# A change to a kernel

A Trainium2 kernel in Tile for eight cores. Each change is traced through the code before it is run; then its result is given, and at the end why.

## The inputs

From the reference program:

~~~python
kernel_name = 'mk_prb_d1_jaxref_r4_2107a5'
_drawn_inputs = setup_float32
def setup_float32(seed: int=0):
    np.random.seed(seed)
    _w = jnp.asarray
    def _L0_attn_setup():
        import jax, jax.numpy as jnp
        import numpy as np
        DIM = 256
        HEADS = 16
        HEAD_DIM = DIM // HEADS
        DECAY = 0.95
        EPS = 1e-05
        def _decay_mask(S, dtype):
            idx = jnp.arange(S)
            diff = (idx[:, None] - idx[None, :]).astype(jnp.float32)
            mask = jnp.where(diff >= 0, jnp.exp(diff * np.log(DECAY)), 0.0)
            return mask.astype(dtype)
        key = jax.random.key(0)
        ks = jax.random.split(key, 11)
        B, S, D = (2, 512, DIM)
        s = 1.0 / np.sqrt(D)
        inp = {'x': jax.random.normal(ks[0], (B, S, D), dtype=jnp.float32), 'Wq': jax.random.normal(ks[1], (D, D), dtype=jnp.float32) * s, 'bq': jnp.zeros((D,), jnp.float32), 'Wk': jax.random.normal(ks[2], (D, D), dtype=jnp.float32) * s, 'bk': jnp.zeros((D,), jnp.float32), 'Wv': jax.random.normal(ks[3], (D, D), dtype=jnp.float32) * s, 'bv': jnp.zeros((D,), jnp.float32), 'Wo': jax.random.normal(ks[4], (D, D), dtype=jnp.float32) * s, 'bo': jnp.zeros((D,), jnp.float32), 'gamma': jnp.ones((D,), jnp.float32), 'beta': jnp.zeros((D,), jnp.float32)}
        return inp
    _L0_attn_in = _L0_attn_setup()
    def _L0_ffn_setup():
        import jax, jax.numpy as jnp
        import numpy as np
        NUM_EXPERTS = 8
        EXPERT_CAPACITY = 2.0
        key = jax.random.key(0)
        k1, k2, k3, k4 = jax.random.split(key, 4)
        B, T, C, H, E = (4, 1024, 256, 1024, NUM_EXPERTS)
        x = jax.random.normal(k1, (B, T, C), jnp.float32)
        gate_w = jax.random.normal(k2, (C, E), jnp.float32) * 0.02
        w1 = jax.random.normal(k3, (E, C, H), jnp.float32) * 0.02
        w2 = jax.random.normal(k4, (E, H, C), jnp.float32) * 0.02
        return {'x': x, 'gate_w': gate_w, 'w1': w1, 'w2': w2}
    _L0_ffn_in = _L0_ffn_setup()
    _d = {'L0_attn_x': _L0_attn_in['x'], 'L0_attn_Wq': _L0_attn_in['Wq'], 'L0_attn_bq': _L0_attn_in['bq'], 'L0_attn_Wk': _L0_attn_in['Wk'], 'L0_attn_bk': _L0_attn_in['bk'], 'L0_attn_Wv': _L0_attn_in['Wv'], 'L0_attn_bv': _L0_attn_in['bv'], 'L0_attn_Wo': _L0_attn_in['Wo'], 'L0_attn_bo': _L0_attn_in['bo'], 'L0_attn_gamma': _L0_attn_in['gamma'], 'L0_attn_beta': _L0_attn_in['beta'], 'L0_ffn_gate_w': _L0_ffn_in['gate_w'], 'L0_ffn_w1': _L0_ffn_in['w1'], 'L0_ffn_w2': _L0_ffn_in['w2']}
    _x0 = _d['L0_attn_x']
    _d['L0_attn_x'] = jax.random.normal(jax.random.fold_in(jax.random.key(0), 1), (32, 512, 256), dtype=_x0.dtype)
    del _x0
    return _d
def setup_float32(seed=0):
    import zlib
    import numpy as np
    out = dict(_drawn_inputs(seed))
    spreads = {'L0_attn_bq': (0.0, 0.1),
     'L0_attn_bk': (0.0, 0.1),
     'L0_attn_bv': (0.0, 0.1),
     'L0_attn_bo': (0.0, 0.8),
     'L0_attn_gamma': (1.0, 0.2),
     'L0_attn_beta': (0.0, 0.1)}
    factors = {'L0_ffn_gate_w': 3.37, 'L0_ffn_w1': 2.975, 'L0_ffn_w2': 2.904}
    for name, (base, spread) in spreads.items():
        noise = np.random.default_rng([zlib.crc32(name.encode()), seed]).standard_normal(out[name].shape)
        drawn = base * np.exp(spread * noise) if base else spread * noise
        out[name] = jnp.asarray(drawn.astype(out[name].dtype))
    for name, factor in factors.items():
        out[name] = (out[name] * factor).astype(out[name].dtype)
    return out
def setup_inputs():
    return {k: jnp.asarray(v).astype(jnp.bfloat16) for k, v in setup_float32(0).items()}
~~~

## The kernel

This version passes the check below.

~~~python
import numpy as np
import concourse.bass as bass
from concourse import mybir
from concourse.libnrt import (
    PhysicalAddress,
    get_dma_mask_from_physical,
    logical_to_physical_core_id,
)
FP32 = mybir.dt.float32
BF16 = mybir.dt.bfloat16
FP16 = mybir.dt.float16
U16 = mybir.dt.uint16
U32 = mybir.dt.uint32
ALU = mybir.AluOpType
ACTF = mybir.ActivationFunctionType
AX = mybir.AxisListType
B = 4
S = 512
D = 256
E = 8
HID = 1024
DECAY = 0.95
EPS = 1e-5
def input_shard_spec():
    return {"L0_attn_x": (("core_a", "core_b", "hbm"), None, None)}
def _constants():
    k = np.arange(128)
    cols = {}
    cols["ident"] = np.eye(128)
    j, i = k[:, None], k[None, :]
    cols["tri"] = np.where(i >= j, DECAY ** (-(j + 1.0)), 0.0)
    blk = (j // 16 == i // 16).astype(np.float64)
    cols["bd"] = blk
    cols["grp"] = blk / 16.0
    cols["l16"] = (j % 16 == i % 16).astype(np.float64)
    cols["gq"] = np.broadcast_to(DECAY ** (i + 1.0), (128, 128))
    cols["rm"] = 2.0 * (j // 16 == np.arange(8)[None, :])
    cols["even"] = ((k // 16) % 2 == 0).astype(np.float64)[:, None]
    cols["odd"] = ((k // 16) % 2 == 1).astype(np.float64)[:, None]
    cols["gk"] = (DECAY ** (127.0 - k))[:, None]
    cols["gj"] = (DECAY ** (-(k + 1.0)))[:, None]
    cols["seg"] = np.where(k % 64 >= 32, 256.0, 0.0)[:, None]
    cols["mhalf"] = np.full((128, 16), -0.5)
    offs, parts, n = {}, [], 0
    for name, a in cols.items():
        offs[name] = (n, n + a.shape[1])
        n += a.shape[1]
        parts.append(a)
    return np.ascontiguousarray(np.concatenate(parts, axis=1).astype(np.float32)), offs
def kernel(tc, ins, outs):
    nc = tc.nc
    out = outs[0]
    x = ins["L0_attn_x"]
    mm = nc.tensor.matmul
    V, A, G, T = nc.vector, nc.scalar, nc.gpsimd, nc.tensor
    table, offs = _constants()
    const_dram = nc.inline_tensor(table, name="kconst")
    from contextlib import ExitStack
    with ExitStack() as es:
        one = es.enter_context(tc.sbuf_pool(name="one", bufs=1))
        wk = es.enter_context(tc.sbuf_pool(name="wk", bufs=2))
        ps = es.enter_context(tc.psum_pool(name="ps", bufs=1))
        dr = es.enter_context(tc.tile_pool(name="dr", bufs=1, space=bass.MemoryType.DRAM))
        recv = dr.tile([B, 7, S, D], BF16, name="recv")
        cc = es.enter_context(tc.collective(replica_groups=[list(range(8))], shared_outs=[recv[:]], sems=5))
        xs = []
        for b in range(B):
            t = one.tile([128, 4, D], BF16, name=f"x{b}")
            nc.sync.dma_start(out=t[:], in_=x[b].rearrange("(c p) d -> p c d", p=128))
            xs.append(t)
        gate = one.tile([128, 2, E], BF16, name="gate")
        nc.sync.dma_start(out=gate[:], in_=ins["L0_ffn_gate_w"].rearrange("(k p) e -> p k e", p=128))
        cst = one.tile([128, table.shape[1]], FP32, name="cst")
        nc.sync.dma_start(out=cst[:], in_=const_dram[:])
        def C(name):
            lo, hi = offs[name]
            return cst[:, lo:hi]
        wq = one.tile([128, 2, D], BF16, name="wq")
        wkv = one.tile([128, 2, 2, D], BF16, name="wkv")
        wo = one.tile([128, 2, D], BF16, name="wo")
        nc.sync.dma_start(out=wq[:], in_=ins["L0_attn_Wq"].rearrange("(k p) d -> p k d", p=128))
        nc.sync.dma_start(out=wkv[:, :, 0, :], in_=ins["L0_attn_Wk"].rearrange("(k p) d -> p k d", p=128))
        nc.sync.dma_start(out=wkv[:, :, 1, :], in_=ins["L0_attn_Wv"].rearrange("(k p) d -> p k d", p=128))
        nc.sync.dma_start(out=wo[:], in_=ins["L0_attn_Wo"].rearrange("(k p) d -> p k d", p=128))
        vec_b = one.tile([128, 5, 2], BF16, name="vec_b")
        for n, key in enumerate(("bq", "bk", "bo", "gamma", "beta")):
            nc.sync.dma_start(out=vec_b[:, n, :], in_=ins["L0_attn_" + key].rearrange("(h p) -> p h", p=128))
        vec = one.tile([128, 5, 2], FP32, name="vec")
        V.tensor_copy(vec[:], vec_b[:])
        bkv = one.tile([128, 2, D], BF16, name="bkv")
        nc.sync.dma_start(out=bkv[:, 0, :], in_=ins["L0_attn_bk"][:].partition_broadcast(128))
        nc.sync.dma_start(out=bkv[:, 1, :], in_=ins["L0_attn_bv"][:].partition_broadcast(128))
        w1 = one.tile([128, E, 2, HID], BF16, name="w1")
        w2 = one.tile([128, E, 8, D], BF16, name="w2")
        for e in range(E):
            nc.sync.dma_start(out=w1[:, e], in_=ins["L0_ffn_w1"][e].rearrange("(k p) h -> p k h", p=128))
            nc.sync.dma_start(out=w2[:, e], in_=ins["L0_ffn_w2"][e].rearrange("(k p) d -> p k d", p=128))
        idb = one.tile([128, 128], BF16, name="idb")
        G.memset(idb[:], 1.0)
        G.affine_select(idb[:], idb[:], [[1, 128]], ALU.is_equal, 0.0, base=0, channel_multiplier=-1)
        warm = one.tile([128, 1], FP32, name="warm")
        V.memset(warm[:], 1.0)
        A.activation(warm[:], warm[:], ACTF.Sqrt)
        eps = one.tile([128, 1], FP32, name="eps")
        V.memset(eps[:], EPS)
        l16 = one.tile([128, 128], FP16, name="l16")
        G.tensor_copy(l16[:], C("l16"))
        tok = one.tile([128, 512], FP16, name="tok")
        G.iota(tok[:], [[1, 512]], base=0, channel_multiplier=0, allow_small_or_imprecise_dtypes=True)
        onesb = one.tile([128, 128], BF16, name="onesb")
        V.memset(onesb[:], 1.0)
        bkm = one.tile([128, 2, 2], FP32, name="bkm")
        V.tensor_scalar(bkm[:, 0, :], vec[:, 1, :], C("even"), None, ALU.mult)
        V.tensor_scalar(bkm[:, 1, :], vec[:, 1, :], C("odd"), None, ALU.mult)
        bkg = one.tile([128, D], FP32, name="bkg")
        V.tensor_scalar(bkg[:], bkv[:, 0, :], C("gk"), None, ALU.mult)
        vp_bufs = []
        for n in range(4):
            t = one.tile([128, 8, 3, 16], BF16, name=f"vp{n}")
            G.memset(t[:], 0.0)
            vp_bufs.append(t)
        def mmtile(shape, dt=FP32, tag="mm", bufs=4):
            return ps.tile(shape, dt, tag=tag, name="mmt", bufs=bufs)
        gs_ps = mmtile([128, E], tag="o", bufs=2)
        for k in range(2):
            mm(gs_ps[:], onesb[:], gate[:, k, :], start=k == 0, stop=k == 1)
        gsum = one.tile([128, E], FP32, name="gsum")
        V.tensor_copy(gsum[:], gs_ps[:])
        st = one.tile([128, 2, 2, B, 6], FP32, name="st")
        mv = one.tile([128, 2, 2, B, 2], FP32, name="mv")
        mvf = mv[:].rearrange("p h s b t -> p (h s b) t")
        sd = one.tile([128, 2, 2, B], FP32, name="sd")
        rstd4 = one.tile([128, 2, 2, B], FP32, name="rstd")
        rstd = rstd4[:].rearrange("p h s b -> p (h s b)")
        nt = one.tile([128, 2, 2, B], FP32, name="nt")
        gp = ps.tile([128, 16, E], FP32, name="gp", tag="o", bufs=2)
        xnT = [None] * B
        for b in range(B):
            tp = mmtile([128, 2, S], BF16)
            for k in range(2):
                for c in range(4):
                    T.transpose(tp[:, k, c * 128:(c + 1) * 128], xs[b][:, c, k * 128:(k + 1) * 128], idb[:])
            for c in range(4):
                sg, hf = c // 2, c % 2
                V.bn_stats(st[:, hf, sg, b, :], xs[b][:, c, :])
            for c in range(4):
                sg, hf = c // 2, c % 2
                V.bn_aggr(mv[:, hf, sg, b, :], st[:, hf, sg, b, :])
            xT = wk.tile([128, 2, S], BF16, name="xT")
            A.copy(xT[:], tp[:])
            A.activation(sd[:, :, :, b], mv[:, :, :, b, 1], ACTF.Sqrt, bias=eps[:])
            r0, n0 = rstd4[:, :, :, b], nt[:, :, :, b]
            V.reciprocal(r0, sd[:, :, :, b])
            V.tensor_tensor(n0, r0, r0, ALU.mult)
            V.scalar_tensor_tensor(n0, mv[:, :, :, b, 1], EPS, n0, ALU.add, ALU.mult)
            V.tensor_scalar(n0, n0, -0.5, 1.5, ALU.mult, ALU.add)
            V.tensor_tensor(r0, r0, n0, ALU.mult)
            for c in range(4):
                sl = (c % 2) * 8 + (c // 2) * 4 + b
                for k in range(2):
                    mm(gp[:, sl, :], xT[:, k, c * 128:(c + 1) * 128], gate[:, k, :], start=k == 0, stop=k == 1)
        def bc(ap, n):
            return ap.unsqueeze(2).to_broadcast([128, 16, n])
        t1 = one.tile([128, 16, E], FP32, name="t1")
        t2 = one.tile([128, 16, E], FP32, name="t2")
        p = one.tile([128, 16, E], FP32, name="p")
        sm = one.tile([128, 16], FP32, name="sm")
        mean = one.tile([128, 16], FP32, name="mean")
        V.tensor_copy(mean[:], mvf[:, :, 0])
        V.tensor_tensor(t1[:], bc(mean[:], E), gsum[:].unsqueeze(1).to_broadcast([128, 16, E]), ALU.mult)
        V.tensor_tensor(t2[:], gp[:], t1[:], ALU.subtract)
        V.tensor_tensor(t1[:], t2[:], bc(rstd, E), ALU.mult)
        V.tensor_reduce(sm[:], t1[:], axis=AX.X, op=ALU.max)
        V.tensor_tensor(t2[:], t1[:], bc(sm[:], E), ALU.subtract)
        A.activation(t1[:], t2[:], ACTF.Exp)
        sm2 = one.tile([128, 16], FP32, name="sm2")
        V.tensor_reduce(sm2[:], t1[:], axis=AX.X, op=ALU.add)
        rc = one.tile([128, 16], FP32, name="rc")
        V.reciprocal(rc[:], sm2[:])
        V.tensor_tensor(p[:], t1[:], bc(rc[:], E), ALU.mult)
        pt_ps = mmtile([64, 2, 128], tag="o", bufs=2)
        pf = p[:].rearrange("p (h s) e -> p h (s e)", h=2)
        for hf in range(2):
            T.transpose(pt_ps[:, hf, :], pf[:, hf, :], C("ident"))
        work = [one.tile([64, 256], FP32, name=f"work{n}") for n in range(2)]
        V.tensor_copy(work[0][:], pt_ps[:].rearrange("p h t -> p (h t)"))
        vals = one.tile([64, 16, 8], FP32, name="vals")
        idxu = one.tile([64, 16, 8], U32, name="idxu")
        for r in range(16):
            cur, nxt = work[r % 2], work[(r + 1) % 2]
            V.max(vals[:, r, :], cur[:])
            V.max_index(idxu[:, r, :], vals[:, r, :], cur[:])
            if r < 15:
                V.match_replace(nxt[:], vals[:, r, :], cur[:], -1.0)
        vi = one.tile([64, 2, 128], FP32, name="vi")
        vir = one.tile([64, 2, 128], FP32, name="vir")
        V.tensor_copy(vi[:, 0, :], vals[:].rearrange("p r e -> p (r e)"))
        V.tensor_scalar(vi[:, 1, :], idxu[:].rearrange("p r e -> p (r e)"), C("seg")[0:64], None, ALU.add)
        V.tensor_copy(vir[:, :, :], vi[:, :, ::-1])
        mg = mmtile([128, 4, 64], tag="o", bufs=2)
        for n in range(2):
            T.transpose(mg[:, n, :], vi[:, n, :], C("ident")[0:64, 0:64])
            T.transpose(mg[:, 2 + n, :], vir[:, n, :], C("ident")[0:64, 0:64])
        ms = one.tile([128, 4, 64], FP32, name="ms")
        V.tensor_copy(ms[:], mg[:])
        va, vb = ms[:, 0, 0:32], ms[:, 2, 32:64]
        ia, ib = ms[:, 1, 0:32], ms[:, 3, 32:64]
        pv = one.tile([128, 32], FP32, name="pv")
        ix = one.tile([128, 32], FP32, name="ix")
        sel = one.tile([128, 32], FP32, name="sel")
        dif = one.tile([128, 32], FP32, name="dif")
        V.tensor_tensor(pv[:], va, vb, ALU.max)
        V.tensor_tensor(sel[:], va, vb, ALU.is_ge)
        V.tensor_tensor(dif[:], ia, ib, ALU.subtract)
        V.tensor_tensor(dif[:], dif[:], sel[:], ALU.mult)
        V.tensor_tensor(ix[:], dif[:], ib, ALU.add)
        rr = one.tile([128, 32, 8], FP16, name="rr")
        V.tensor_tensor(
            rr[:],
            ix[:].unsqueeze(2).to_broadcast([128, 32, 8]),
            C("rm").unsqueeze(1).to_broadcast([128, 32, 8]),
            ALU.mult,
        )
        iw_ps = mmtile([128, 32, 8], tag="o", bufs=2)
        mm(iw_ps[:].rearrange("p a b -> p (a b)"), l16[:], rr[:].rearrange("p a b -> p (a b)"), start=True, stop=True)
        iw = one.tile([128, 32, 8], U16, name="iw")
        V.tensor_copy(iw[:], iw_ps[:])
        def normalize(b):
            xn = wk.tile([128, 4, D], BF16, name="xn")
            for c in range(4):
                sl = (c % 2) * 8 + (c // 2) * 4 + b
                V.tensor_scalar(xn[:, c, :], xs[b][:, c, :], mvf[:, sl, 0:1], rstd[:, sl:sl + 1], ALU.subtract, ALU.mult)
            tp2 = mmtile([128, 2, S], BF16)
            for k in range(2):
                for c in range(4):
                    T.transpose(tp2[:, k, c * 128:(c + 1) * 128], xn[:, c, k * 128:(k + 1) * 128], idb[:])
            t = one.tile([128, S, 2], BF16, name=f"xnT{b}")
            A.copy(t[:].rearrange("p s k -> p k s"), tp2[:])
            xnT[b] = t
        gq4 = C("gq").unsqueeze(1).to_broadcast([128, 4, 128])
        tri4 = C("tri").unsqueeze(1).to_broadcast([128, 4, 128])
        bd2 = C("bd").unsqueeze(1).to_broadcast([128, 2, 128])
        ynT = [None] * B
        count = [0]
        def attention(b):
            normalize(b)
            xt = xnT[b]
            q = wk.tile([128, 2, S], BF16, name="q")
            ke = wk.tile([128, 2, S], BF16, name="ke")
            ko = wk.tile([128, 2, S], BF16, name="ko")
            for h in range(2):
                t = mmtile([128, S])
                for k in range(2):
                    mm(t[:], wq[:, k, h * 128:(h + 1) * 128], xt[:, :, k], start=k == 0, stop=k == 1)
                V.scalar_tensor_tensor(
                    q[:, h, :].rearrange("p (c i) -> p c i", c=4),
                    t[:].rearrange("p (c i) -> p c i", c=4),
                    vec[:, 0, h:h + 1], gq4, ALU.add, ALU.mult)
                t = mmtile([128, S])
                for k in range(2):
                    mm(t[:], wkv[:, k, 0, h * 128:(h + 1) * 128], xt[:, :, k], start=k == 0, stop=k == 1)
                A.activation(ke[:, h, :], t[:], ACTF.Identity, bias=bkm[:, 0, h:h + 1], scale=C("even"))
                A.activation(ko[:, h, :], t[:], ACTF.Identity, bias=bkm[:, 1, h:h + 1], scale=C("odd"))
            aT = wk.tile([128, 2, S], BF16, name="aT")
            sbd = None
            for c in range(4):
                cs = slice(c * 128, (c + 1) * 128)
                t = mmtile([128, 2, D])
                lo = 0 if c < 3 else 1
                for k in range(2):
                    mm(t[:, lo:, :], xt[:, cs, k], wkv[:, k, lo:, :], start=k == 0, stop=k == 1)
                vp = vp_bufs[count[0] % 4]
                count[0] += 1
                V.tensor_tensor(
                    vp[:, :, 0::2, :],
                    t[:, 1, :].rearrange("p (g t e) -> p g t e", t=2, e=16),
                    bkv[:, 1, :].rearrange("p (g t e) -> p g t e", t=2, e=16),
                    ALU.add)
                if c < 3:
                    kn = wk.tile([128, D], BF16, name="kn")
                    V.scalar_tensor_tensor(kn[:], t[:, 0, :], C("gk"), bkg[:], ALU.mult, ALU.add)
                sT = wk.tile([128, 4, 4, 128], BF16, name="sT")
                sc = [mmtile([128, 4, 128]) for _ in range(4)]
                for n in range(4):
                    h, par = n // 2, n % 2
                    kk = ko if par else ke
                    for r in range(4):
                        rs = slice(32 * r, 32 * r + 32)
                        mm(sc[r][:, n, :], kk[rs, h, cs], q[rs, h, cs], start=True, stop=True)
                for r in range(4):
                    if r % 2 == 0:
                        V.tensor_tensor(sT[:, r], sc[r][:], tri4, ALU.mult)
                    else:
                        A.activation(sT[:, r], sc[r][:], ACTF.Copy, scale=C("gj"))
                        G.affine_select(sT[:, r], sT[:, r], [[0, 4], [1, 128]], ALU.is_ge, 0.0,
                                        base=0, channel_multiplier=-1)
                at = mmtile([128, 2, 128])
                for h in range(2):
                    if c > 0:
                        for r in range(4):
                            rs = slice(32 * r, 32 * r + 32)
                            mm(at[rs, h, :], sbd[:, h, rs], q[:, h, cs], start=True, stop=False)
                    for par in range(2):
                        for r in range(4):
                            rs = slice(32 * r, 32 * r + 32)
                            w = vp[:, h * 4 + r, par:par + 2, :].rearrange("p t e -> p (t e)")
                            mm(at[rs, h, :], w, sT[:, r, h * 2 + par, :], start=(c == 0 and par == 0), stop=par == 1)
                A.copy(aT[:, :, cs], at[:])
                if c < 3:
                    kv = mmtile([128, 2, 128])
                    for h in range(2):
                        mm(kv[:, h, :], kn[:, h * 128:(h + 1) * 128],
                           vp[:, h * 4:h * 4 + 4, 0::2, :], start=True, stop=True)
                    new = wk.tile([128, 2, 128], BF16, name="sbd")
                    if c == 0:
                        V.tensor_tensor(new[:], kv[:], bd2, ALU.mult)
                    else:
                        tmp = wk.tile([128, 2, 128], FP32, name="kvm")
                        V.tensor_tensor(tmp[:], kv[:], bd2, ALU.mult)
                        V.scalar_tensor_tensor(new[:], sbd[:], float(DECAY ** 128), tmp[:], ALU.mult, ALU.add)
                    sbd = new
            mv2 = wk.tile([128, 2, 2], FP32, name="mv2")
            yts = []
            for h in range(2):
                t = mmtile([128, S])
                for k in range(2):
                    mm(t[:], wo[:, k, h * 128:(h + 1) * 128], aT[:, k, :], start=k == 0, stop=k == 1)
                s6 = wk.tile([128, 6], FP32, name="s6")
                V.bn_stats(s6[:], t[:])
                V.bn_aggr(mv2[:, h, :], s6[:])
                yts.append(t)
            me = wk.tile([128, 2, 2], FP32, name="me")
            sq = wk.tile([128, 2], FP32, name="sq")
            V.tensor_tensor(me[:, 0, :], mv2[:, :, 0], vec[:, 2, :], ALU.add)
            V.tensor_tensor(sq[:], me[:, 0, :], me[:, 0, :], ALU.mult)
            V.tensor_tensor(me[:, 1, :], mv2[:, :, 1], sq[:], ALU.add)
            gps = mmtile([128, 4])
            mm(gps[:], C("grp"), me[:].rearrange("p a b -> p (a b)"), start=True, stop=True)
            gm = wk.tile([128, 2, 2], FP32, name="gm")
            V.tensor_copy(gm[:], gps[:].rearrange("p (a b) -> p a b", a=2))
            gv = wk.tile([128, 2], FP32, name="gv")
            V.tensor_tensor(gv[:], gm[:, 0, :], gm[:, 0, :], ALU.mult)
            V.scalar_tensor_tensor(gv[:], gm[:, 1, :], EPS, gv[:], ALU.add, ALU.subtract)
            gr = wk.tile([128, 2], FP32, name="gr")
            G.tensor_tensor(gr[:], gv[:], C("mhalf")[:, 0:2], ALU.pow)
            ga = wk.tile([128, 2], FP32, name="ga")
            gb = wk.tile([128, 2], FP32, name="gb")
            V.tensor_tensor(ga[:], gr[:], vec[:, 3, :], ALU.mult)
            V.tensor_tensor(gb[:], vec[:, 2, :], gm[:, 0, :], ALU.subtract)
            V.tensor_tensor(gb[:], gb[:], ga[:], ALU.mult)
            V.tensor_tensor(gb[:], gb[:], vec[:, 4, :], ALU.add)
            yn = one.tile([128, 2, S], BF16, name=f"ynT{b}")
            for h in range(2):
                A.activation(yn[:, h, :], yts[h][:], ACTF.Identity, bias=gb[:, h:h + 1], scale=ga[:, h:h + 1])
            ynT[b] = yn
        outb = [None] * B
        pieces = {0: [(0, 0, 4)], 1: [(1, 0, 4)], 2: [(2, 0, 4)], 3: [(3, 0, 2), (4, 2, 4)]}
        out_r = out.rearrange("(c b) t d -> c b t d", b=B)
        def send(b):
            for arm in tc.SwitchCoreId([mybir.EngineType.Pool, mybir.EngineType.SP], n=256):
                rank = arm.logical % 8
                base = arm.logical - rank
                phys = [logical_to_physical_core_id(base + r, arm.node_id_4, trn_type="TRN2") for r in range(8)]
                if rank == 0:
                    if b == 0:
                        cc.wait_entry_barrier(synchronizes=[recv[:]])
                    inc = sum(bin(get_dma_mask_from_physical(phys[r], phys[0])).count("1") for r in range(1, 8))
                    for n, c0, c1 in pieces[b]:
                        nc.sync.dma_start(
                            out=out_r[0, b, c0 * 128:c1 * 128, :].rearrange("(c p) d -> p c d", p=128),
                            in_=outb[b][:, c0:c1, :])
                    for n, c0, c1 in pieces[b]:
                        src = recv[b, :, c0 * 128:c1 * 128, :]
                        cc.wait_inc(cc.sems[n], inc, acquire=[src])
                        nc.sync.dma_start(out=out_r[1:8, b, c0 * 128:c1 * 128, :], in_=src)
                else:
                    pa = PhysicalAddress.from_phys(phys[0], node_id=arm.node_id_4)
                    mask = get_dma_mask_from_physical(phys[rank], phys[0])
                    for n, c0, c1 in pieces[b]:
                        cc.remote_dma(
                            recv[b, rank - 1, c0 * 128:c1 * 128, :].rearrange("(c p) d -> p c d", p=128),
                            outb[b][:, c0:c1, :],
                            remote_sem=cc.sems[n],
                            pid=pa.pnc, routing_id=pa.rid, dma_engine_mask=mask)
        def experts(b):
            ob = [ps.tile([128, 2, D], FP32, name="ob", tag="o", bufs=2) for _ in range(2)]
            xins = []
            for e in range(E):
                xin = wk.tile([128, 128, 2], BF16, name="xin", bufs=16)
                G.indirect_copy(xin[:], xnT[b][:], iw[:, b * E + e, :], i_know_this_is_slow=True)
                xins.append(xin)
            for c in range(4):
                for h in range(2):
                    mm(ob[c // 2][:, c % 2, h * 128:(h + 1) * 128], ynT[b][:, h, c * 128:(c + 1) * 128], idb[:],
                       start=(c % 2 == 0 and h == 0), stop=False, skip_group_check=True)
            hTs, ys = {}, {}
            def up(e):
                hT = wk.tile([128, 8, 128], BF16, name="hT", bufs=3)
                for half in range(2):
                    hp = ps.tile([128, 4, 128], FP32, name="hp", tag="e", bufs=2)
                    for c in range(4):
                        hc = half * 4 + c
                        for k in range(2):
                            mm(hp[:, c, :], w1[:, e, k, hc * 128:(hc + 1) * 128], xins[e][:, :, k], start=k == 0, stop=k == 1)
                    A.activation(hT[:, half * 4:half * 4 + 4, :], hp[:], ACTF.Gelu)
                hTs[e] = hT
            def down(e):
                yp = ps.tile([128, D], FP32, name="yp", tag="e", bufs=2)
                for hc in range(8):
                    mm(yp[:], hTs[e][:, hc, :], w2[:, e, hc, :], start=hc == 0, stop=hc == 7)
                y = wk.tile([128, D], BF16, name="y", bufs=4)
                A.copy(y[:], yp[:])
                ys[e] = y
            def combine(e):
                be = b * E + e
                pt = wk.tile([128, S], BF16, name="pt", bufs=8)
                V.tensor_scalar(pt[:], tok[:], ix[:, be:be + 1], pv[:, be:be + 1], ALU.is_equal, ALU.mult)
                for c in range(4):
                    mm(ob[c // 2][:, c % 2, :], pt[:, c * 128:(c + 1) * 128], ys[e][:],
                       start=False, stop=(e == E - 1 and c % 2 == 1), skip_group_check=True)
            for e in range(E + 2):
                if e < E:
                    up(e)
                if 0 <= e - 1 < E:
                    down(e - 1)
                if 0 <= e - 2 < E:
                    combine(e - 2)
            o = one.tile([128, 4, D], BF16, name=f"outb{b}")
            for j in range(2):
                V.tensor_tensor(o[:, 2 * j:2 * j + 2, :], ob[j][:], xs[b][:, 2 * j:2 * j + 2, :], ALU.add)
            outb[b] = o
            send(b)
        attention(0)
        attention(1)
        experts(0)
        attention(2)
        experts(1)
        attention(3)
        experts(2)
        experts(3)
~~~

## The check

Each version is built for the chip and then run in the instruction-level simulator with its race detector on. The run must end, and the outputs must be finite and agree with the reference within bounds. A version can fail by a data race, a semaphore race, a deadlock, NaN or inf, wrong values, a read of memory that it has not written, or a refusal by the build. The simulator fills memory that was never written with NaN and refuses most reads of bytes that still belong to an earlier tile. Tile gives a tile its slot at its first write; tiles of one tag take their slots in the order in which the code first writes them, while other ready work may be reordered; a deadlock over slots is found when the kernel is built.

## Change 1, to the kernel above

~~~diff
--- before.py
+++ after.py
@@ -121,11 +121,6 @@
             vp_bufs.append(t)
         def mmtile(shape, dt=FP32, tag="mm", bufs=4):
             return ps.tile(shape, dt, tag=tag, name="mmt", bufs=bufs)
-        gs_ps = mmtile([128, E], tag="o", bufs=2)
-        for k in range(2):
-            mm(gs_ps[:], onesb[:], gate[:, k, :], start=k == 0, stop=k == 1)
-        gsum = one.tile([128, E], FP32, name="gsum")
-        V.tensor_copy(gsum[:], gs_ps[:])
         st = one.tile([128, 2, 2, B, 6], FP32, name="st")
         mv = one.tile([128, 2, 2, B, 2], FP32, name="mv")
         mvf = mv[:].rearrange("p h s b t -> p (h s b) t")
@@ -135,30 +130,74 @@
         nt = one.tile([128, 2, 2, B], FP32, name="nt")
         gp = ps.tile([128, 16, E], FP32, name="gp", tag="o", bufs=2)
         xnT = [None] * B
-        for b in range(B):
+        xTs = [None] * B
+        def raw_transpose(b):
             tp = mmtile([128, 2, S], BF16)
             for k in range(2):
                 for c in range(4):
                     T.transpose(tp[:, k, c * 128:(c + 1) * 128], xs[b][:, c, k * 128:(k + 1) * 128], idb[:])
-            for c in range(4):
-                sg, hf = c // 2, c % 2
-                V.bn_stats(st[:, hf, sg, b, :], xs[b][:, c, :])
-            for c in range(4):
-                sg, hf = c // 2, c % 2
-                V.bn_aggr(mv[:, hf, sg, b, :], st[:, hf, sg, b, :])
             xT = wk.tile([128, 2, S], BF16, name="xT")
             A.copy(xT[:], tp[:])
-            A.activation(sd[:, :, :, b], mv[:, :, :, b, 1], ACTF.Sqrt, bias=eps[:])
-            r0, n0 = rstd4[:, :, :, b], nt[:, :, :, b]
-            V.reciprocal(r0, sd[:, :, :, b])
-            V.tensor_tensor(n0, r0, r0, ALU.mult)
-            V.scalar_tensor_tensor(n0, mv[:, :, :, b, 1], EPS, n0, ALU.add, ALU.mult)
-            V.tensor_scalar(n0, n0, -0.5, 1.5, ALU.mult, ALU.add)
-            V.tensor_tensor(r0, r0, n0, ALU.mult)
+            xTs[b] = xT
+        def gates(b):
             for c in range(4):
                 sl = (c % 2) * 8 + (c // 2) * 4 + b
                 for k in range(2):
-                    mm(gp[:, sl, :], xT[:, k, c * 128:(c + 1) * 128], gate[:, k, :], start=k == 0, stop=k == 1)
+                    mm(gp[:, sl, :], xTs[b][:, k, c * 128:(c + 1) * 128], gate[:, k, :], start=k == 0, stop=k == 1)
+        def stats(b):
+            for c in range(4):
+                V.bn_stats(st[:, c % 2, c // 2, b, :], xs[b][:, c, :])
+            for c in range(4):
+                V.bn_aggr(mv[:, c % 2, c // 2, b, :], st[:, c % 2, c // 2, b, :])
+        def rstds(bs):
+            r0, n0, v0 = rstd4[:, :, :, bs], nt[:, :, :, bs], mv[:, :, :, bs, 1]
+            A.activation(sd[:, :, :, bs], v0, ACTF.Sqrt, bias=eps[:])
+            yield
+            V.reciprocal(r0, sd[:, :, :, bs])
+            V.tensor_tensor(n0, r0, r0, ALU.mult)
+            V.scalar_tensor_tensor(n0, v0, EPS, n0, ALU.add, ALU.mult)
+            V.tensor_scalar(n0, n0, -0.5, 1.5, ALU.mult, ALU.add)
+            V.tensor_tensor(r0, r0, n0, ALU.mult)
+            yield
+        def normalize(b):
+            xn = wk.tile([128, 4, D], BF16, name="xn")
+            for c in range(4):
+                sl = (c % 2) * 8 + (c // 2) * 4 + b
+                G.tensor_scalar(xn[:, c, :], xs[b][:, c, :], mvf[:, sl, 0:1], rstd[:, sl:sl + 1], ALU.subtract, ALU.mult)
+            tp2 = mmtile([128, 2, S], BF16)
+            for k in range(2):
+                for c in range(4):
+                    T.transpose(tp2[:, k, c * 128:(c + 1) * 128], xn[:, c, k * 128:(k + 1) * 128], idb[:])
+            t = one.tile([128, S, 2], BF16, name=f"xnT{b}")
+            A.copy(t[:].rearrange("p s k -> p k s"), tp2[:])
+            xnT[b] = t
+        gsum = one.tile([128, E], FP32, name="gsum")
+        ET = mybir.EngineType
+        with tc.manual_schedule(engines={ET.PE, ET.DVE, ET.Activation}):
+            raw_transpose(0)
+            stats(0)
+            g0 = rstds(slice(0, 1))
+            next(g0)
+            raw_transpose(1)
+            gates(0)
+            stats(1)
+            next(g0)
+            normalize(0)
+            raw_transpose(2)
+            gates(1)
+            stats(2)
+            raw_transpose(3)
+            gates(2)
+            stats(3)
+            g1 = rstds(slice(1, 4))
+            next(g1)
+            gs_ps = mmtile([128, E], tag="o", bufs=2)
+            gates(3)
+            for k in range(2):
+                mm(gs_ps[:], onesb[:], gate[:, k, :], start=k == 0, stop=k == 1)
+            A.activation(warm[:], warm[:], ACTF.Exp)
+            V.tensor_copy(gsum[:], gs_ps[:])
+            next(g1)
         def bc(ap, n):
             return ap.unsqueeze(2).to_broadcast([128, 16, n])
         t1 = one.tile([128, 16, E], FP32, name="t1")
@@ -178,72 +217,14 @@
         rc = one.tile([128, 16], FP32, name="rc")
         V.reciprocal(rc[:], sm2[:])
         V.tensor_tensor(p[:], t1[:], bc(rc[:], E), ALU.mult)
-        pt_ps = mmtile([64, 2, 128], tag="o", bufs=2)
-        pf = p[:].rearrange("p (h s) e -> p h (s e)", h=2)
-        for hf in range(2):
-            T.transpose(pt_ps[:, hf, :], pf[:, hf, :], C("ident"))
-        work = [one.tile([64, 256], FP32, name=f"work{n}") for n in range(2)]
-        V.tensor_copy(work[0][:], pt_ps[:].rearrange("p h t -> p (h t)"))
-        vals = one.tile([64, 16, 8], FP32, name="vals")
-        idxu = one.tile([64, 16, 8], U32, name="idxu")
-        for r in range(16):
-            cur, nxt = work[r % 2], work[(r + 1) % 2]
-            V.max(vals[:, r, :], cur[:])
-            V.max_index(idxu[:, r, :], vals[:, r, :], cur[:])
-            if r < 15:
-                V.match_replace(nxt[:], vals[:, r, :], cur[:], -1.0)
-        vi = one.tile([64, 2, 128], FP32, name="vi")
-        vir = one.tile([64, 2, 128], FP32, name="vir")
-        V.tensor_copy(vi[:, 0, :], vals[:].rearrange("p r e -> p (r e)"))
-        V.tensor_scalar(vi[:, 1, :], idxu[:].rearrange("p r e -> p (r e)"), C("seg")[0:64], None, ALU.add)
-        V.tensor_copy(vir[:, :, :], vi[:, :, ::-1])
-        mg = mmtile([128, 4, 64], tag="o", bufs=2)
-        for n in range(2):
-            T.transpose(mg[:, n, :], vi[:, n, :], C("ident")[0:64, 0:64])
-            T.transpose(mg[:, 2 + n, :], vir[:, n, :], C("ident")[0:64, 0:64])
-        ms = one.tile([128, 4, 64], FP32, name="ms")
-        V.tensor_copy(ms[:], mg[:])
-        va, vb = ms[:, 0, 0:32], ms[:, 2, 32:64]
-        ia, ib = ms[:, 1, 0:32], ms[:, 3, 32:64]
-        pv = one.tile([128, 32], FP32, name="pv")
-        ix = one.tile([128, 32], FP32, name="ix")
-        sel = one.tile([128, 32], FP32, name="sel")
-        dif = one.tile([128, 32], FP32, name="dif")
-        V.tensor_tensor(pv[:], va, vb, ALU.max)
-        V.tensor_tensor(sel[:], va, vb, ALU.is_ge)
-        V.tensor_tensor(dif[:], ia, ib, ALU.subtract)
-        V.tensor_tensor(dif[:], dif[:], sel[:], ALU.mult)
-        V.tensor_tensor(ix[:], dif[:], ib, ALU.add)
-        rr = one.tile([128, 32, 8], FP16, name="rr")
-        V.tensor_tensor(
-            rr[:],
-            ix[:].unsqueeze(2).to_broadcast([128, 32, 8]),
-            C("rm").unsqueeze(1).to_broadcast([128, 32, 8]),
-            ALU.mult,
-        )
-        iw_ps = mmtile([128, 32, 8], tag="o", bufs=2)
-        mm(iw_ps[:].rearrange("p a b -> p (a b)"), l16[:], rr[:].rearrange("p a b -> p (a b)"), start=True, stop=True)
-        iw = one.tile([128, 32, 8], U16, name="iw")
-        V.tensor_copy(iw[:], iw_ps[:])
-        def normalize(b):
-            xn = wk.tile([128, 4, D], BF16, name="xn")
-            for c in range(4):
-                sl = (c % 2) * 8 + (c // 2) * 4 + b
-                V.tensor_scalar(xn[:, c, :], xs[b][:, c, :], mvf[:, sl, 0:1], rstd[:, sl:sl + 1], ALU.subtract, ALU.mult)
-            tp2 = mmtile([128, 2, S], BF16)
-            for k in range(2):
-                for c in range(4):
-                    T.transpose(tp2[:, k, c * 128:(c + 1) * 128], xn[:, c, k * 128:(k + 1) * 128], idb[:])
-            t = one.tile([128, S, 2], BF16, name=f"xnT{b}")
-            A.copy(t[:].rearrange("p s k -> p k s"), tp2[:])
-            xnT[b] = t
         gq4 = C("gq").unsqueeze(1).to_broadcast([128, 4, 128])
         tri4 = C("tri").unsqueeze(1).to_broadcast([128, 4, 128])
         bd2 = C("bd").unsqueeze(1).to_broadcast([128, 2, 128])
         ynT = [None] * B
         count = [0]
-        def attention(b):
-            normalize(b)
+        def attention(b, light):
+            if xnT[b] is None:
+                normalize(b)
             xt = xnT[b]
             q = wk.tile([128, 2, S], BF16, name="q")
             ke = wk.tile([128, 2, S], BF16, name="ke")
@@ -256,6 +237,7 @@
                     q[:, h, :].rearrange("p (c i) -> p c i", c=4),
                     t[:].rearrange("p (c i) -> p c i", c=4),
                     vec[:, 0, h:h + 1], gq4, ALU.add, ALU.mult)
+                yield
                 t = mmtile([128, S])
                 for k in range(2):
                     mm(t[:], wkv[:, k, 0, h * 128:(h + 1) * 128], xt[:, :, k], start=k == 0, stop=k == 1)
@@ -268,16 +250,24 @@
                 t = mmtile([128, 2, D])
                 lo = 0 if c < 3 else 1
                 for k in range(2):
-                    mm(t[:, lo:, :], xt[:, cs, k], wkv[:, k, lo:, :], start=k == 0, stop=k == 1)
+                    mm(t[:, lo:, :], xt[:, cs, k], wkv[:, k, lo:, :], start=k == 0, stop=k == 1 and not light)
+                if light:
+                    mm(t[:, lo:, :], onesb[0:1, :], bkv[0:1, lo:, :], start=False, stop=True)
                 vp = vp_bufs[count[0] % 4]
                 count[0] += 1
-                V.tensor_tensor(
-                    vp[:, :, 0::2, :],
-                    t[:, 1, :].rearrange("p (g t e) -> p g t e", t=2, e=16),
-                    bkv[:, 1, :].rearrange("p (g t e) -> p g t e", t=2, e=16),
-                    ALU.add)
-                if c < 3:
-                    kn = wk.tile([128, D], BF16, name="kn")
+                kn = wk.tile([128, D], BF16, name="kn")
+                if light:
+                    A.copy(vp[:, :, 0::2, :], t[:, 1, :].rearrange("p (g t e) -> p g t e", t=2, e=16))
+                    if c < 3:
+                        A.activation(kn[:], t[:, 0, :], ACTF.Copy, scale=C("gk"))
+                else:
+                    V.tensor_tensor(
+                        vp[:, :, 0::2, :],
+                        t[:, 1, :].rearrange("p (g t e) -> p g t e", t=2, e=16),
+                        bkv[:, 1, :].rearrange("p (g t e) -> p g t e", t=2, e=16),
+                        ALU.add)
+                    yield
+                if c < 3 and not light:
                     V.scalar_tensor_tensor(kn[:], t[:, 0, :], C("gk"), bkg[:], ALU.mult, ALU.add)
                 sT = wk.tile([128, 4, 4, 128], BF16, name="sT")
                 sc = [mmtile([128, 4, 128]) for _ in range(4)]
@@ -288,7 +278,7 @@
                         rs = slice(32 * r, 32 * r + 32)
                         mm(sc[r][:, n, :], kk[rs, h, cs], q[rs, h, cs], start=True, stop=True)
                 for r in range(4):
-                    if r % 2 == 0:
+                    if r % 2 == 0 and not light:
                         V.tensor_tensor(sT[:, r], sc[r][:], tri4, ALU.mult)
                     else:
                         A.activation(sT[:, r], sc[r][:], ACTF.Copy, scale=C("gj"))
@@ -314,10 +304,13 @@
                     new = wk.tile([128, 2, 128], BF16, name="sbd")
                     if c == 0:
                         V.tensor_tensor(new[:], kv[:], bd2, ALU.mult)
+                        yield
                     else:
                         tmp = wk.tile([128, 2, 128], FP32, name="kvm")
                         V.tensor_tensor(tmp[:], kv[:], bd2, ALU.mult)
+                        yield
                         V.scalar_tensor_tensor(new[:], sbd[:], float(DECAY ** 128), tmp[:], ALU.mult, ALU.add)
+                        yield
                     sbd = new
             mv2 = wk.tile([128, 2, 2], FP32, name="mv2")
             yts = []
@@ -327,6 +320,7 @@
                     mm(t[:], wo[:, k, h * 128:(h + 1) * 128], aT[:, k, :], start=k == 0, stop=k == 1)
                 s6 = wk.tile([128, 6], FP32, name="s6")
                 V.bn_stats(s6[:], t[:])
+                yield
                 V.bn_aggr(mv2[:, h, :], s6[:])
                 yts.append(t)
             me = wk.tile([128, 2, 2], FP32, name="me")
@@ -334,6 +328,7 @@
             V.tensor_tensor(me[:, 0, :], mv2[:, :, 0], vec[:, 2, :], ALU.add)
             V.tensor_tensor(sq[:], me[:, 0, :], me[:, 0, :], ALU.mult)
             V.tensor_tensor(me[:, 1, :], mv2[:, :, 1], sq[:], ALU.add)
+            yield
             gps = mmtile([128, 4])
             mm(gps[:], C("grp"), me[:].rearrange("p a b -> p (a b)"), start=True, stop=True)
             gm = wk.tile([128, 2, 2], FP32, name="gm")
@@ -341,6 +336,7 @@
             gv = wk.tile([128, 2], FP32, name="gv")
             V.tensor_tensor(gv[:], gm[:, 0, :], gm[:, 0, :], ALU.mult)
             V.scalar_tensor_tensor(gv[:], gm[:, 1, :], EPS, gv[:], ALU.add, ALU.subtract)
+            yield
             gr = wk.tile([128, 2], FP32, name="gr")
             G.tensor_tensor(gr[:], gv[:], C("mhalf")[:, 0:2], ALU.pow)
             ga = wk.tile([128, 2], FP32, name="ga")
@@ -353,6 +349,70 @@
             for h in range(2):
                 A.activation(yn[:, h, :], yts[h][:], ACTF.Identity, bias=gb[:, h:h + 1], scale=ga[:, h:h + 1])
             ynT[b] = yn
+        att = [attention(0, True), attention(1, False)]
+        def step():
+            while att:
+                try:
+                    next(att[0])
+                    return
+                except StopIteration:
+                    att.pop(0)
+        pt_ps = mmtile([64, 2, 128], tag="o", bufs=2)
+        pf = p[:].rearrange("p (h s) e -> p h (s e)", h=2)
+        for hf in range(2):
+            T.transpose(pt_ps[:, hf, :], pf[:, hf, :], C("ident"))
+        work = [one.tile([64, 256], FP32, name=f"work{n}") for n in range(3)]
+        vals = one.tile([64, 16, 8], FP32, name="vals")
+        idxu = one.tile([64, 16, 8], U32, name="idxu")
+        idxf = one.tile([64, 16, 8], FP32, name="idxf")
+        with tc.manual_schedule(engines={ET.DVE}):
+            cur = pt_ps[:].rearrange("p h t -> p (h t)")
+            for r in range(16):
+                V.max(vals[:, r, :], cur)
+                step()
+                if r < 15:
+                    nxt = work[r % 3][:]
+                    V.match_replace(nxt, vals[:, r, :], cur, -1.0)
+                V.max_index(idxu[:, r, :], vals[:, r, :], cur)
+                cur = nxt
+            V.tensor_scalar(idxf[:], idxu[:], C("seg")[0:64], None, ALU.add)
+        vf = vals[:].rearrange("p r e -> p (r e)")
+        xf = idxf[:].rearrange("p r e -> p (r e)")
+        vir = one.tile([64, 2, 128], FP32, name="vir")
+        V.tensor_copy(vir[32:64, 0, :], vf[32:64, ::-1])
+        V.tensor_copy(vir[32:64, 1, :], xf[32:64, ::-1])
+        mg = mmtile([128, 4, 32], tag="o", bufs=2)
+        idf = C("ident")
+        T.transpose(mg[:, 0, :], vf[0:32, :], idf[0:32, 0:32])
+        T.transpose(mg[:, 1, :], xf[0:32, :], idf[0:32, 0:32])
+        T.transpose(mg[:, 2, :], vir[32:64, 0, :], idf[32:64, 32:64])
+        T.transpose(mg[:, 3, :], vir[32:64, 1, :], idf[32:64, 32:64])
+        ms = one.tile([128, 4, 32], FP32, name="ms")
+        V.tensor_copy(ms[:], mg[:])
+        va, ia, vb, ib = (ms[:, n, :] for n in range(4))
+        pv = one.tile([128, 32], FP32, name="pv")
+        ix = one.tile([128, 32], FP32, name="ix")
+        sel = one.tile([128, 32], FP32, name="sel")
+        dif = one.tile([128, 32], FP32, name="dif")
+        V.tensor_tensor(sel[:], va, vb, ALU.is_ge)
+        V.tensor_tensor(dif[:], ia, ib, ALU.subtract)
+        V.tensor_tensor(dif[:], dif[:], sel[:], ALU.mult)
+        V.tensor_tensor(ix[:], dif[:], ib, ALU.add)
+        V.tensor_tensor(pv[:], va, vb, ALU.max)
+        rr = one.tile([128, 32, 8], FP16, name="rr")
+        iw_ps = mmtile([128, 32, 8], tag="o", bufs=2)
+        iw = one.tile([128, 32, 8], U16, name="iw")
+        for lo, hi in ((0, 8), (8, 32)):
+            n = hi - lo
+            V.tensor_tensor(
+                rr[:, lo:hi, :],
+                ix[:, lo:hi].unsqueeze(2).to_broadcast([128, n, 8]),
+                C("rm").unsqueeze(1).to_broadcast([128, n, 8]),
+                ALU.mult,
+            )
+            mm(iw_ps[:, lo:hi, :].rearrange("p a b -> p (a b)"), l16[:],
+               rr[:, lo:hi, :].rearrange("p a b -> p (a b)"), start=True, stop=True)
+            V.tensor_copy(iw[:, lo:hi, :], iw_ps[:, lo:hi, :])
         outb = [None] * B
         pieces = {0: [(0, 0, 4)], 1: [(1, 0, 4)], 2: [(2, 0, 4)], 3: [(3, 0, 2), (4, 2, 4)]}
         out_r = out.rearrange("(c b) t d -> c b t d", b=B)
@@ -389,10 +449,6 @@
                 xin = wk.tile([128, 128, 2], BF16, name="xin", bufs=16)
                 G.indirect_copy(xin[:], xnT[b][:], iw[:, b * E + e, :], i_know_this_is_slow=True)
                 xins.append(xin)
-            for c in range(4):
-                for h in range(2):
-                    mm(ob[c // 2][:, c % 2, h * 128:(h + 1) * 128], ynT[b][:, h, c * 128:(c + 1) * 128], idb[:],
-                       start=(c % 2 == 0 and h == 0), stop=False, skip_group_check=True)
             hTs, ys = {}, {}
             def up(e):
                 hT = wk.tile([128, 8, 128], BF16, name="hT", bufs=3)
@@ -417,7 +473,7 @@
                 V.tensor_scalar(pt[:], tok[:], ix[:, be:be + 1], pv[:, be:be + 1], ALU.is_equal, ALU.mult)
                 for c in range(4):
                     mm(ob[c // 2][:, c % 2, :], pt[:, c * 128:(c + 1) * 128], ys[e][:],
-                       start=False, stop=(e == E - 1 and c % 2 == 1), skip_group_check=True)
+                       start=(e == 0 and c % 2 == 0), stop=False, skip_group_check=True)
             for e in range(E + 2):
                 if e < E:
                     up(e)
@@ -425,16 +481,23 @@
                     down(e - 1)
                 if 0 <= e - 2 < E:
                     combine(e - 2)
+            for c in range(4):
+                for h in range(2):
+                    mm(ob[c // 2][:, c % 2, h * 128:(h + 1) * 128], ynT[b][:, h, c * 128:(c + 1) * 128], idb[:],
+                       start=False, stop=(c % 2 == 1 and h == 1), skip_group_check=True)
             o = one.tile([128, 4, D], BF16, name=f"outb{b}")
             for j in range(2):
                 V.tensor_tensor(o[:, 2 * j:2 * j + 2, :], ob[j][:], xs[b][:, 2 * j:2 * j + 2, :], ALU.add)
             outb[b] = o
             send(b)
-        attention(0)
-        attention(1)
+        def run(g):
+            for _ in g:
+                pass
+        for g in att:
+            run(g)
         experts(0)
-        attention(2)
+        run(attention(2, False))
         experts(1)
-        attention(3)
+        run(attention(3, False))
         experts(2)
         experts(3)
~~~

### Trace

1. The diff, hunk by hunk.
 - Front: `gs_ps` moves later. The loop over `b` becomes `raw_transpose`, `gates`, `stats`, `rstds`, `normalize` (now on `G`), called under `manual_schedule` of PE, DVE and Activation. Tags `mm`, `o`, `xT`, `xn`.
 - Attention becomes a generator with a `light` form: a K=1 bias matmul, copies on `A`, a mask on `G`. `kn` is allocated for every `c`.
 - Top-k: reads `pt_ps` directly, three `work` tiles, new `idxf`, attention steps interleaved on DVE.
 - Merge: `vir` is filled in partitions 32:64 only, `mg` becomes [128,4,32], with transposes from partitions 0:32 and 32:64.
 - `iw` is built in two column ranges of one `iw_ps`.
 - Experts: the `ynT` matmuls move to the end and the start flag moves to `combine(0)`.

2. Does the fixed order in the front form a cycle?
 - PE: transposes 0, transposes 1, gates 0, `normalize(0)` transposes, transposes 2, gates 1, transposes 3, gates 2, gates 3, gs.
 - ACT: xT0, Sqrt for b=0, xT1, xnT0, xT2, xT3, Sqrt for 1:4, Exp.
 - DVE: stats 0, stats 1, the rest of rstds for 0, stats 2, stats 3, the `gsum` copy, rstds 1:4.
 - The xnT0 copy needs PE, which needs `xn` from `G`, which needs rstd 0 from DVE, which needs the first Sqrt. Each of these is earlier in its queue.
 - `xT` has two slots. xT2 takes xT0's after `gates(0)`, and xT3 takes xT1's after `gates(1)`; both readers are traced earlier. No cycle.

3. Do the sliced rstd operands cover every column before use? `slice(0, 1)` fills b=0 before `normalize(0)`; `slice(1, 4)` fills b=1..3 before `t1[:]` reads `rstd`. The h and s strides in `rstd4` are 8 and 4, and in `mv` 16 and 8, so those two dims merge. `G.tensor_scalar` has only SBUF operands, legal for an engine without PSUM access. `warm` becomes exp(1) and feeds nothing. Closed.

4. Slots of tag `o`: `gp` is first written in `gates(0)`, `gs_ps` after `gates(3)`. `gs_ps` frees at the `gsum` copy, `gp` at `t2`. Then come `pt_ps`, `mg`, `iw_ps` and the two `ob`, each predecessor read out in earlier code. PSUM stays at 4 `mm` + 2 `o` + 2 `e` = 8 banks.

5. Light attention values.
 - `mm(t[:, lo:, :], onesb[0:1, :], bkv[0:1, lo:, :], start=False, stop=True)` adds bk and bv to the open group. It covers the same 512 columns, or 256 at c=3.
 - `kn` is then (k+bk)·gk, the same as k·gk+bkg. `vp` is v+bv.
 - For even r, Copy with `gj` plus the select i−j>=0 equals `tri`.
 - The K=1 matmul uses row tile 0, which overlaps the K=128 matmuls before it into that bank. It cannot run beside them on disjoint rows. Closed.
 - `kn` at c=3 is neither written nor read, so no slot is taken at a first write.

6. Generator trips. The yields of `attention(0, True)` are 2 for q, 1+2+2 for the state, 2 for bn_stats, 1 for `me` and 1 for `gv`: 11 in total. Step 12 (r=11) runs its tail and starts attention 1 up to its first q. Steps 13 to 16 reach q h=1, vp c=0, `new` c=0 and vp c=1. The final `for g in att` then holds only attention 1 and finishes it. Can DVE wait on itself? Every attention DVE op depends only on code traced before it. At most `yts` and `gps`, three of the four `mm` slots, are held, and `normalize(1)` comes after their readers. Before `sc` takes four slots, `t` has been read by `vp` and `kn`. No cycle.

7. Top-k buffers. r=0: `cur` = `pt_ps`, `nxt` = work0. r=1: work0 to work1. r=7: work0 (6%3) to work1 (7%3). r=14: work1 to work2. r=15: reads work2 with no replace. `max_index` after `match_replace` reads `cur`, which is untouched. `step()` lies between `max` and `match_replace`, not inside a match pair. The only tensor in PSUM is `cur`. Closed.

8. The merge, first its values. Partitions 0:32 hold tokens 0..255 and 32:64 tokens 256..511, with `seg` adding 256 there. `va, ia, vb, ib` match the order of writes into `mg[:, 0..3, :]`. `vir[0:32]` is unwritten, but only `vir[32:64]` is read. Values agree.

9. Then its place in the array. `T.transpose(mg[:, 1, :], xf[0:32, :], idf[0:32, 0:32])` has K=32 at partition 0: row tile 0. `T.transpose(mg[:, 2, :], vir[32:64, 0, :], idf[32:64, 32:64])` has K=32 at partition 32: row tile 32. Both write all 128 partitions of `mg`, 4·32·4 = 512 bytes, in one bank. Does anything order them? The third transpose waits for the `vir` copies on DVE, which wait for `vals` and, for the second copy, `idxf`. No DVE instruction there waits for transposes 0 or 1; `ms` reads `mg` only after all four. On one queue the order is issue order. The Trainium skill, in its TensorE page, says matmuls in distinct row groups run concurrently, starting about 4 ns apart. Its PSUM page says different row tiles may not access one bank at the same time, that software must order them, and that two such writes raise a collision or give wrong sums.

10. Would program-order completion save step 9? Completion in pc order does not keep the streams apart; the PSUM page measured the collision under that order. Tile gives two TensorE instructions in one bank queue order only, not enough across row tiles. The surrounding kernel writes `sc = [mmtile([128, 4, 128]) for _ in range(4)]`, one bank per row tile r. `at` uses column tiles with K=128. The earlier `mg` took all transposes from partitions 0:64, one row position. So this pairing is new. The gap made by the `vir` copies is only timing, not an edge. Finding: two unordered PE writes into one bank.

11. `iw_ps`: the second matmul's start clears bits, not data, and the first copy reads columns 0:64. Tile serializes PE against DVE in one bank. Both use K=128. Closed.

12. Experts: `combine(0)` with c=0 starts the bank of `ob[0]`. c=1 without start finds clear bits and overwrites. c=2 and c=3 do the same in `ob[1]`. The closing `ynT` matmuls accumulate, with stop at c%2==1, h==1. All K=128. Closed.

13. Weighing: the flow, slots and values trace clean. The one fault is `mg`, shared by row tiles 0 and 32 with no edge between them, a PSUM bank conflict. It is met if the check judges such writes by order, or if the transposes overlap; whether it does so is the remaining doubt. The forecast is a data race.

Verdict before the run: it fails with a data race (chance of passing: 36 in 100).

### Result

The version failed with a data race.

~~~text
concourse.bass_interp.WorkerRaceCondition: Worker process crashed during simulation: 1 (exit code 1), 2 (exit code 1), 3 (exit code 1), 4 (exit code 1), 5 (exit code 1), 6 (exit code 1), 7 (exit code 1), 8 (exit code 1)
Worker 1 raised bass_rust.PsumBankConflict: PSUM bank conflict (core 0): PE WRITE(mmt_830) and the earlier PE WRITE(mmt_830) both use PSUM bank 0, partitions 0-31, and nothing orders them: the earlier instruction is PE instruction #657 and engine PE is only synchronized with PE instructions through #639. PSUM collision: two Tensor Engine matmuls from different row tiles (stationary operands at SBUF partitions 0 and 32, tiling mode 32x128) write the same PSUM bank quadrant (partitions 0-127 and 0-127) without ordering. The PE array runs different row tiles of one tiling mode concurrently; on tr [cut]
Prior Instruction I-832 :  PE Matmult wait:S[DVE_88]>=137 out=[dt.float32@mmt_830_set+32:[[128, 128], [1, 32]]] in=[dt.float32@cst_119_set:[[797, 32], [1, 32]], dt.float32@idxf_360_set:[[128, 32], [1, 128]]] start_tensor_calc=True stop_tensor_calc=True is_transpose=True tile_size=(32, 128) tile_position=(0, 0)  layer=timed_kernel
Current Instruction I-833 :  PE Matmult out=[dt.float32@mmt_830_set+64:[[128, 128], [1, 32]]] in=[dt.float32@cst_119_set+25536:[[797, 32], [1, 32]], dt.float32@vir_827_set+8192:[[256, 32], [1, 128]]] start_tensor_calc=True stop_tensor_calc=True is_transpose=True tile_size=(32, 128) tile_position=(32, 0)  layer=timed_kernel
Prior Instruction Traceback:
File "kernel.py", line 387, in kernel
T.transpose(mg[:, 1, :], xf[0:32, :], idf[0:32, 0:32])
Current Instruction Traceback:
File "kernel.py", line 388, in ti
~~~

## Trying a fix

Step 9 found it: PE instruction #657 (I-832) is the transpose of `xf[0:32, :]` at tile position (0, 0), and I-833 is that of `vir[32:64, 0, :]` at (32, 0). Both write `mmt_830`, which is `mg`, in bank 0. Each row tile needs its own bank.

~~~diff
--- before.py
+++ after.py
@@ -382,12 +382,13 @@
         V.tensor_copy(vir[32:64, 0, :], vf[32:64, ::-1])
         V.tensor_copy(vir[32:64, 1, :], xf[32:64, ::-1])
-        mg = mmtile([128, 4, 32], tag="o", bufs=2)
+        mg = [mmtile([128, 2, 32], tag="o", bufs=2) for _ in range(2)]
         idf = C("ident")
-        T.transpose(mg[:, 0, :], vf[0:32, :], idf[0:32, 0:32])
-        T.transpose(mg[:, 1, :], xf[0:32, :], idf[0:32, 0:32])
-        T.transpose(mg[:, 2, :], vir[32:64, 0, :], idf[32:64, 32:64])
-        T.transpose(mg[:, 3, :], vir[32:64, 1, :], idf[32:64, 32:64])
+        T.transpose(mg[0][:, 0, :], vf[0:32, :], idf[0:32, 0:32])
+        T.transpose(mg[0][:, 1, :], xf[0:32, :], idf[0:32, 0:32])
+        T.transpose(mg[1][:, 0, :], vir[32:64, 0, :], idf[32:64, 32:64])
+        T.transpose(mg[1][:, 1, :], vir[32:64, 1, :], idf[32:64, 32:64])
         ms = one.tile([128, 4, 32], FP32, name="ms")
-        V.tensor_copy(ms[:], mg[:])
+        for n in range(2):
+            V.tensor_copy(ms[:, 2 * n:2 * n + 2, :], mg[n][:])
         va, ia, vb, ib = (ms[:, n, :] for n in range(4))
         pv = one.tile([128, 32], FP32, name="pv")
~~~

Two live tiles of tag `o` lie in different banks, so row tiles 0 and 32 no longer meet. The tag keeps its 2 slots and PSUM its 8 banks: `gp`, `gs_ps` and `pt_ps` have been read out by then, and `iw_ps` waits only for a `ms` copy. The order in `ms` stays `va, ia, vb, ib`. The remaining risk is a second fault in the merge or the experts that this one hid; a pass is likely. Chance of passing: 85 in 100.

The patched version passed the check.

The pass confirms that one `mg` tile per row tile cures the fault for the check; the patched version was not run on a chip. It adds no order between the transposes and keeps every part of the change, at the price of a second bank and a second copy into `ms`. "Each row tile needs its own bank" is too strong: an order between the second and third transposes would also serve.

## Why change 1 failed

The rule stands in the Trainium skill's PSUM page: different row tiles may not access one PSUM bank at the same time, and software must order them; disjoint columns do not help. Before the change all four transposes started at partition 0, so one row position protected them. A chip would be exposed too: that page measured collision errors or silently wrong sums for such pairs; this kernel on a chip is not run.

The trace in hindsight. The forecast was right. Steps 9 and 10 decided it and hold: step 9 found the two row tiles in one bank of `mg`, and its pair, second against third transpose, is the one reported; step 10 refused completion order as protection. Two details there are loose: the third transpose reads only `vir[32:64, 0, :]`, which the first `vir` copy writes, and the message prints no wait on I-833, so the gap that step 10 grants between the two transposes is not borne out. The result settles step 13's doubt whether the check judges such writes by order. The pass of the patched version agrees with step 13 that flow, slots and values are sound, as far as the check can tell.

To carry over. When a change moves matmul or transpose operands to a new start partition, list the row tile of each TensorE write into a PSUM tile; two different row tiles of one tiling mode in one bank and quadrant need an order beyond the queue, or separate banks.
